# A change to a kernel

A Trainium2 kernel in raw Bass. Each change is traced through the code before it is run; then its result is given, and at the end why.

## The inputs

From the reference program:

~~~python
kernel_name = 'mk_decoder_preln_d2_seqx_r4_d5b6ad'
~~~

The reference program's inputs, by name, type and shape:

~~~text
x: float32 [4, 512, 256]
ctx_512: float32 [4, 1024, 128]
L0_attn_Wq: float32 [256, 256]
L0_attn_bq: float32 [256]
L0_attn_Wk: float32 [256, 256]
L0_attn_bk: float32 [256]
L0_attn_Wv: float32 [256, 256]
L0_attn_bv: float32 [256]
L0_xattn_Wk: float32 [256, 256]
L0_xattn_bk: float32 [256]
L0_xattn_Wq: float32 [256, 256]
L0_xattn_bq: float32 [256]
L0_xattn_Wv: float32 [256, 256]
L0_xattn_bv: float32 [256]
L0_xattn_Wck: float32 [128, 256]
L0_xattn_bck: float32 [256]
L0_xattn_Wcq: float32 [256, 256]
L0_xattn_bcq: float32 [256]
L0_xattn_Wcv: float32 [128, 256]
L0_xattn_bcv: float32 [256]
L0_xattn_Wp: float32 [256, 256]
L0_xattn_bp: float32 [256]
L0_ffn_weight: float32 [256, 256]
L0_ffn_bias: float32 [256]
L1_attn_W_qkv: float32 [256, 768]
L1_attn_b_qkv: float32 [768]
L1_attn_W_out: float32 [256, 256]
L1_attn_b_out: float32 [256]
L1_attn_w_sur: float32 [256]
L1_attn_b_sur: float32 []
L1_attn_threshold: float32 []
L1_xattn_ln1_g: float32 [256]
L1_xattn_ln1_b: float32 [256]
L1_xattn_ln2_g: float32 [256]
L1_xattn_ln2_b: float32 [256]
L1_xattn_a1_wq: float32 [16, 256, 32]
L1_xattn_a1_wk: float32 [16, 256, 32]
L1_xattn_a1_wv: float32 [16, 256, 32]
L1_xattn_a1_li1_w: float32 [512, 256]
L1_xattn_a1_li1_b: float32 [256]
L1_xattn_a1_lnx_g: float32 [256]
L1_xattn_a1_lnx_b: float32 [256]
L1_xattn_a1_lny_g: float32 [256]
L1_xattn_a1_lny_b: float32 [256]
L1_xattn_a1_ln3_g: float32 [256]
L1_xattn_a1_ln3_b: float32 [256]
L1_xattn_a1_li2_w: float32 [256, 1024]
L1_xattn_a1_li2_b: float32 [1024]
L1_xattn_a1_li3_w: float32 [1024, 256]
L1_xattn_a1_li3_b: float32 [256]
L1_xattn_a2_wq: float32 [16, 256, 32]
L1_xattn_a2_wk: float32 [16, 128, 32]
L1_xattn_a2_wv: float32 [16, 128, 32]
L1_xattn_a2_li1_w: float32 [512, 256]
L1_xattn_a2_li1_b: float32 [256]
L1_xattn_a2_lnx_g: float32 [256]
L1_xattn_a2_lnx_b: float32 [256]
L1_xattn_a2_lny_g: float32 [128]
L1_xattn_a2_lny_b: float32 [128]
L1_xattn_a2_ln3_g: float32 [256]
L1_xattn_a2_ln3_b: float32 [256]
L1_xattn_a2_li2_w: float32 [256, 1024]
L1_xattn_a2_li2_b: float32 [1024]
L1_xattn_a2_li3_w: float32 [1024, 256]
L1_xattn_a2_li3_b: float32 [256]
L1_ffn_Wg: float32 [256, 8]
L1_ffn_bg: float32 [8]
L1_ffn_W1: float32 [8, 256, 1024]
L1_ffn_b1: float32 [8, 1024]
L1_ffn_W2: float32 [8, 1024, 256]
L1_ffn_b2: float32 [8, 256]
~~~

## The kernel

This version passes the check below. Parts that the changes do not touch are left out, as marked.

~~~python
from contextlib import ExitStack, contextmanager
import concourse.bass as bass
from concourse import mybir
F32 = mybir.dt.float32
BF16 = mybir.dt.bfloat16
U32 = mybir.dt.uint32
ALU = mybir.AluOpType
ACT = mybir.ActivationFunctionType
AX = mybir.AxisListType
P = 128
B, T, C = 4, 512, 256
TC, CC = 1024, 128
QT, KT, CT = T // P, C // P, TC // P
H, J = 16, 4
HG, W = H // J, 32
D16 = C // H
BANK = 512
EPS = 1e-5
BIG, FAR = 1e30, 2e9
F = 4 * C
FT = F // P
NE = 8
# ... lines 23 to 27 left out
        ctx.enter_context(nc.allow_non_contiguous_dma(reason="bias vectors to columns, once"))
        psum = ctx.enter_context(nc.psum_tensor("psum", [P, 8, BANK], F32))
        x5 = nc.dram_tensor("x_after_layers", [B, P, QT, C], F32, kind="Internal").ap()
        ident = ctx.enter_context(nc.sbuf_tensor("ident", [P, P], F32))
        nhalf = ctx.enter_context(nc.sbuf_tensor("nhalf", [P, QT * QT], F32))
# ... lines 33 to 40 left out
def stage(nc, tag, *names):
    with ExitStack() as s:
        sems = [s.enter_context(nc.semaphore(f"{tag}_{n}")) for n in names]
        with nc.Block() as block:
            yield (block, *sems)
        nums = sorted(x.num for x in sems)
        while nums:
            n = next((i for i, v in enumerate(nums) if v != nums[0] + i), len(nums))
            nc.all_engine_barrier(sems_to_clear=range(nums[0], nums[0] + n))
            nums = nums[n:]
def chained(eng, sem):
    count = [0]
    def then(ins):
        count[0] += 1
        ins.then_inc(sem, 1)
        eng.wait_ge(sem, count[0])
    return then
def norm_stats(nc, tag, src, stats, mv, rstd, eps_var, nhalf, n, sems):
    chain, var_ready, rstd_ready = sems
    def on_vector(dve, then, i=0, src=src, row=None):
# ... lines 61 to 74 left out
    def on_pool(pool, i=0):
        pool.wait_ge(var_ready, i + 1)
        pool.tensor_tensor(rstd[:, 0:n], eps_var[:, 0:n], nhalf[:, 0:n], ALU.pow).then_inc(rstd_ready, 1)
    return on_vector, on_pool
def decoder_layers(nc, es, dram, x5, psum, ident, nhalf, b1c):
    def sb(name, shape, dt=F32):
        return es.enter_context(nc.sbuf_tensor(name, shape, dt))
# ... lines 82 to 101 left out
    rows = sb("rows", [P, 11, C])
    R = {n: rows[:, i, :] for i, n in enumerate(
# ... lines 104 to 107 left out
    Ccol, at, column_of = {}, 0, {}
# ... lines 109 to 131 left out
    stats, mv = sb("stats", [P, CT, 6]), sb("mv", [P, CT, 2])
    eps_var, rstd = sb("eps_var", [P, CT]), sb("rstd", [P, CT])
# ... lines 134 to 137 left out
    V = vbig[:, 0:QT * H * W].rearrange("p (k n) -> p k n", k=QT)
# ... lines 139 to 265 left out
        then(dve.tensor_reduce(amax, s3, AX.X, ALU.max, apply_absolute_value=True))
# ... lines 267 to 286 left out
        def _(dve):
            then = chained(dve, dc)
            then(dve.tensor_tensor(colB[:, 0, :], colB[:, 0, :], colB[:, 1, :], ALU.add))
            quantise(dve, then, xa[:, 0:KT, :], KT, xo[:, 0:KT, :], xh[:, 0:KT, :],
                     work[:, 0:KT * C].rearrange("p (t n) -> p t n", t=KT), amax[:, 0:16], scale[:, 0:16], rscale[:, 0:16])
            dve.sem_inc(quant, 1)
        @block.tensor
        def _(pe):
            pe.transpose(psum[:, KT, 0:n_cols], vectors, ident[0:n_cols, 0:n_cols])
            pe.transpose(psum[:, KT + 1, 0:NE * FT], expert_biases, ident[0:NE * FT, 0:NE * FT])
            pe.wait_ge(quant, 1)
            for n in range(KT):
                for k in range(KT):
                    last = pe.transpose(psum[:, k, n * P:(n + 1) * P], xa[:, n, k * P:(k + 1) * P], ident[:, :])
            last.then_inc(turned, 1)
        @block.scalar
        def _(act):
            act.wait_ge(turned, 1)
            act.copy(wC[:, :, :], psum[:, 0:KT, 0:C])
            act.copy(cols[:, 0:n_cols], psum[:, KT, 0:n_cols])
            act.copy(b1c[:, :, :].rearrange("p e f -> p (e f)"), psum[:, KT + 1, 0:NE * FT])
    def keep_running(pe, times, bank, at=3 * P):
        for _ in range(times):
# ... lines 310 to 313 left out
        jobs, before, loading = first or ((), None, None)
# ... lines 315 to 322 left out
                def _(sp):
                    loading(sp)
            @block.gpsimd
            def _(pool):
                if before is not None:
                    before(pool, chained(pool, pc))
                    pool.sem_inc(prepared, 1)
                for i in range(len(passes)):
                    on_pool(pool, i)
# ... lines 332 to 406 left out
    def products(tag, jobs, before=None, start_wait=None, storing=None):
        on = {"act": [j for j in jobs if j[0] == "act"], "dve": [j for j in jobs if j[0] == "dve"]}
# ... lines 409 to 415 left out
            def _(pe):
                if start_wait is not None:
                    pe.wait_ge(*start_wait)
                for i, (_e, pairs, n, _f) in enumerate(jobs):
                    if i >= 8:
                        e, count = place[i - 8]
                        pe.wait_ge(free[e], count)
                    for k, (lhsT, rhs) in enumerate(pairs):
                        last = pe.matmul(psum[:, i % 8, 0:n], lhsT, rhs, start=(k == 0),
                                         stop=(k == len(pairs) - 1))
                    last.then_inc(summed, 1)
# ... lines 427 to 432 left out
            def _(act):
                evacuate(act, "act")
            @block.vector
            def _(dve):
                if before is not None:
                    dve.wait_ge(prepared, 1)
                evacuate(dve, "dve")
            @block.gpsimd
            def _(pool):
                if before is not None:
                    before(pool, chained(pool, pc))
                    pool.sem_inc(prepared, 1)
            if storing is not None:
                @block.sync
                def _(sp):
                    for t in range(QT):
                        sp.wait_ge(dve_free, t + 1)
                        storing(sp, t).then_inc(stored, 16)
                    sp.wait_ge(stored, 16 * QT)
# ... lines 452 to 474 left out
        at = turn_at[0] + 1 + 4
# ... lines 476 to 486 left out
        kts, halves, scale = n_keys // P, n_keys // BANK, W ** -0.5
        order = list(range(kts))[::-1] if anti else list(range(kts))
# ... lines 489 to 511 left out
        for i, (kind, g, u) in enumerate(events):
# ... lines 513 to 523 left out
        before = list(range(n_before))
        early, during = spread_events(turn_at, kts)
        in_a_quad, since, asked = 3 if terms is None else 2, 0, 0
        then_event = []
        for kind, _g, _h in jobs[len(first):]:
# ... lines 529 to 534 left out
        at = nm * W // 2
        found, at = scr[:, at:at + 2 * nm], at + 2 * nm
# ... lines 537 to 793 left out
    def narrow_heads(tag, q, k, v, V, n_keys, QTg, KTg, MQ, MK, causal=False, add=None):
        (wq, bq, srcQ), (wk, bk, srcK), wv = q, k, v
        kts, halves, scale = n_keys // P, n_keys // BANK, D16 ** -0.5
# ... lines 797 to 814 left out
        for i, (kind, g, u) in enumerate(events):
# ... lines 816 to 822 left out
        before = list(range(n_before))
        early, during = spread_events(turn_at, kts)
        in_a_quad, since, asked = 3, 0, 0
        then_event = []
        for kind, _g, _h in jobs[len(first):]:
# ... lines 828 to 854 left out
        with stage(nc, tag, "projected", "taken", "split_by_pool", "stored", "placed_a", "placed_b", "measured", "freed",
# ... lines 856 to 879 left out
            def _(pe):
# ... lines 881 to 901 left out
                def event(i):
# ... lines 903 to 912 left out
                    if kind == "quad":
# ... lines 914 to 919 left out
                        for j in range(J):
                            r = W * j
                            last = pe.matmul(psum[:, 4 + j, 0:n], QTg[r:r + W, g, t * P:(t + 1) * P],
                                             KTg[r:r + W, g, h * BANK:h * BANK + n], start=not causal, stop=True,
                                             skip_group_check=True)
# ... lines 925 to 932 left out
                    pe.matmul(ring(i)[:, 0:n], MQ[0:ROWS, g % 2, j, t * P:(t + 1) * P],
                              MK[0:ROWS, g % 2, j, h * BANK:h * BANK + n], start=not causal, stop=True,
                              skip_group_check=True).then_inc(measured, 1)
# ... lines 936 to 1022 left out
            def _(pool):
# ... lines 1024 to 1030 left out
                if causal:
                    for n, (g, kt) in enumerate(steps):
                        for p in range(2):
# ... lines 1034 to 1036 left out
                            pool.affine_select(d, d, [[0, 2], [1, P]], ALU.is_ge, 0.0, base=0,
                                               channel_multiplier=-1).then_inc(masked, 1)
# ... lines 1039 to 1100 left out
    def divide(dve, then, g, spread_in, divided, g0=0, add=None):
# ... lines 1102 to 1111 left out
    e.Ccol, e.R, e.ROWS, e.V, e.Vc, e.add_rows, e.amax = \
        Ccol, R, ROWS, V, Vc, add_rows, amax
    e.whole_heads, e.stack, e.colQK, e.nhalf, e.minus_one = whole_heads, stack, colQK, nhalf, minus_one
# ... lines 1115 to 1117 left out
    e.dram, e.hT, e.ident, e.into_rows, e.load_qkv = \
# ... lines 1119 to 1121 left out
    e.mv, e.eps_var, e.rstd = mv, eps_var, rstd
# ... lines 1123 to 1126 left out
    e.parts2, e.prob, e.products, e.psum,  e.quantise, e.stats, e.hide_below = \
# ... lines 1128 to 1136 left out
    e.w_li2, e.w_li3, e.w_sur, e.work, e.x, e.x5, e.xT = \
# ... lines 1138 to 1140 left out
    with nc.Fori(0, B, hint_back_edge=True) as b:
# ... lines 1142 to 1144 left out
        def _(sp):
            sp.wait_ge(slot_loaded[0], 48)
            sp.wait_ge(rows_in, 32)
def batch(e, b):
    nc, dram, psum, R, Ccol, ident = e.nc, e.dram, e.psum, e.R, e.Ccol, e.ident
    x, xh, xa, xo, xT, yT2, yT = e.x, e.xh, e.xa, e.xo, e.xT, e.yT2, e.yT
    one = bass.ds(b, 1)
# ... lines 1152 to 1174 left out
    x5 = e.x5[one].rearrange("o p t c -> p (o t) c")
# ... lines 1176 to 1181 left out
def twice_normed(e, first, gain, turns):
    nc, psum, ident, x, xh, xa = e.nc, e.psum, e.ident, e.x, e.xh, e.xa
    stats, mv, eps_var, rstd = e.stats, e.mv, e.eps_var, e.rstd
# ... lines 1185 to 1187 left out
    with stage(nc, "Do", "prepared", "joined", "added", "dc", "var_ready", "rstd_ready", "normed", "turned") as (
# ... lines 1189 to 1205 left out
        def _(act):
            for h in range(2):
                act.wait_ge(turned, h + 1)
                for target, g, b_ in turns:
                    for k in range(KT):
                        act.activation(target[:, k, h * N:(h + 1) * N], psum[:, h, k * N:(k + 1) * N], ACT.Identity,
                                       bias=b_[:, k:k + 1], scale=g[:, k:k + 1])
        @block.gpsimd
        def _(pool):
            for t in range(QT):
                pool.tensor_tensor(x[:, t, :], x[:, t, :], row, ALU.add).then_inc(prepared, 1)
            for h in range(2):
                s = slice(2 * h, 2 * h + 2)
                for i in range(2):
                    pool.wait_ge(var_ready, 2 * h + i + 1)
                    pool.tensor_tensor(rstd[:, s], eps_var[:, s], e.nhalf[:, 0:2], ALU.pow).then_inc(rstd_ready, 1)
        @block.vector
        def _(dve):
# ... lines 1224 to 1250 left out
            def normalise(h):
                dve.wait_ge(rstd_ready, 2 * h + 2)
                for t in HALVES[h]:
                    dve.tensor_scalar(xh[:, t, :], xa[:, t, :], mv[:, t, 0:1], rstd[:, t:t + 1],
                                      ALU.subtract, ALU.mult).then_inc(normed, 1)
# ... lines 1256 to 1265 left out
def mlp_unit(e, i, target, storing=None, then_norms=None, following=None):
    nc, psum, ident, R, Ccol = e.nc, e.psum, e.ident, e.R, e.Ccol
    a = f"L1_xattn_a{i}_"
    w_li1, xo, xa, xh, xT, hT, yT = e.w_li1[i - 1], e.xo, e.xa, e.xh, e.xT, e.hT, e.yT
    stats, mv, eps_var, rstd = e.stats, e.mv, e.eps_var, e.rstd
# ... lines 1271 to 1284 left out
    with stage(nc, f"u{i}", "prepared", "joined", "added", "dc", "var_ready", "rstd_ready", "normed", "turned", "xT_in",
# ... lines 1286 to 1308 left out
        def _(pe):
# ... lines 1310 to 1316 left out
            def turn(h, round_, bank):
                pe.wait_ge(normed, QT * round_ + 2 * h + 2)
                for k in range(KT):
                    for t in HALVES[h]:
                        c = k * N + t % 2 * P
                        last = pe.transpose(psum[:, bank, c:c + P], xh[:, t, k * P:(k + 1) * P], ident[:, :])
                last.then_inc(turned, 1)
# ... lines 1324 to 1417 left out
        def _(dve):
# ... lines 1419 to 1431 left out
            def normalise(n, h, src):
                dve.wait_ge(rstd_ready, n)
                for t in HALVES[h]:
                    dve.tensor_scalar(xh[:, t, :], src[:, t, :], mv[:, t, 0:1], rstd[:, t:t + 1],
                                      ALU.subtract, ALU.mult).then_inc(normed, 1)
# ... lines 1437 to 1475 left out
def beginning(e, affine):
    nc, psum, ident, x, xh, xT = e.nc, e.psum, e.ident, e.x, e.xh, e.xT
# ... lines 1478 to 1481 left out
    stats = e.scr[:, 0:6 * QT].rearrange("p (t s) -> p t s", s=6)
    mv = e.scr[:, 32:32 + 2 * QT].rearrange("p (t s) -> p t s", s=2)
    eps_var, rstd = e.scr[:, 48:48 + QT], e.scr[:, 64:64 + QT]
    parts = [(t, n0, n) for t in range(QT) for n0, n in ((0, 2 * C), (2 * C, C))]
    with stage(nc, "front", "dc", "var_ready", "rstd_ready", "normed", "turned", "xT_in", "summed", "taken",
# ... lines 1487 to 1518 left out
        def _(act):
            act.wait_ge(raw_turned, 1)
            act.copy(cT.rearrange("p k (a n) -> p (k a) n", n=BANK), psum[:, 6:8, :]).then_inc(raw_in, 1)
            for h in range(2):
                act.wait_ge(turned, h + 1)
                act.copy(xT[:, :, h * N:(h + 1) * N], psum[:, h, :].rearrange("p (k n) -> p k n", k=KT)).then_inc(xT_in, 1)
            act.wait_ge(cn_turned, 1)
            act.activation(cnT.rearrange("p k (a n) -> p (k a) n", n=BANK), psum[:, 6:8, :], ACT.Identity,
                           bias=affine[1][:, 0:1], scale=affine[0][:, 0:1])
        @block.gpsimd
        def _(pool):
            for h in range(2):
                s = slice(2 * h, 2 * h + 2)
                pool.wait_ge(var_ready, h + 1)
                pool.tensor_tensor(rstd[:, s], eps_var[:, s], e.nhalf[:, 0:2], ALU.pow).then_inc(rstd_ready, 1)
            pool.wait_ge(var_ready, 3)
            pool.tensor_tensor(e.rstd[:, 0:CT], e.eps_var[:, 0:CT], e.nhalf[:, 0:CT], ALU.pow).then_inc(rstd_ready, 1)
        @block.vector
        def _(dve):
            then = chained(dve, dc)
            def variance(h):
# ... lines 1540 to 1546 left out
                dve.tensor_scalar(eps_var[:, s], mv[:, s, 1], EPS, None, ALU.add).then_inc(var_ready, 1)
            def normalise(h):
                dve.wait_ge(rstd_ready, h + 1)
                for t in HALVES[h]:
                    dve.tensor_scalar(xh[:, t, :], x[:, t, :], mv[:, t, 0:1], rstd[:, t:t + 1],
                                      ALU.subtract, ALU.mult).then_inc(normed, 1)
# ... lines 1553 to 1556 left out
            def normalise_context(t):
                if t == 0:
                    dve.wait_ge(rstd_ready, 3)
                dve.tensor_scalar(cn[:, t, :], context[:, t, :], e.mv[:, t, 0:1], e.rstd[:, t:t + 1],
                                  ALU.subtract, ALU.mult).then_inc(cn_made, 1)
# ... lines 1562 to 1572 left out
            dve.tensor_scalar(e.eps_var[:, 0:CT], e.mv[:, 0:CT, 1], EPS, None, ALU.add).then_inc(var_ready, 1)
# ... lines 1574 to 1579 left out
def landmark_attention(e):
    nc, psum, x, ident = e.nc, e.psum, e.x, e.ident
# ... lines 1582 to 1591 left out
    with stage(nc, "Asm", "maxed", "exped", "dc", "soft", "turned", "copied", "lm", "lm_in", "k2",
# ... lines 1593 to 1597 left out
        def _(sp):
            e.load_kv(sp)
# ... lines 1600 to 1627 left out
        def _(act):
            act.wait_ge(maxed, 1)
            for t in range(QT):
                for i in range(2):
                    c = 2 * t + i
                    act.activation(half(t, i), half(t, i), ACT.Exp, bias=mxq[:, c:c + 1],
                                   accum_out=sums[:, c:c + 1]).then_inc(exped, 1)
            act.wait_ge(turned, 1)
            act.copy(qkT, psum[:, 0:4, :]).then_inc(copied, 1)
            act.wait_ge(k2, 1)
            act.copy(k1T, psum[0:L, 6, 0:T]).then_inc(k1_in, 1)
        @block.tensor
        def _(pe):
# ... lines 1641 to 1655 left out
            pe.wait_ge(copied, 1)
# ... lines 1657 to 1684 left out
def fp6_linear(e, first):
    nc, psum, x, xh = e.nc, e.psum, e.x, e.xh
# ... lines 1687 to 1691 left out
    with stage(nc, "Cq", "dc", "quant", "turned", "projected", "taken") as (
            block, dc, quant, turned, projected, taken):
        @block.sync
        def _(sp):
            sp.wait_ge(taken, 2 * HG)
            sp.dma_start(e.a2_keys, e.work[:, 4096:8192]).then_inc(e.a2_stored, 16)
            sp.wait_ge(taken, len(jobs))
            sp.dma_start(e.a2_values, e.work[:, 0:4096]).then_inc(e.a2_stored, 16)
        @block.vector
        def _(dve):
            then = chained(dve, dc)
            e.quantise(dve, then, xh[:, :, :], QT, *sc, e.amax, e.scale, e.rscale)
            dve.sem_inc(quant, 1)
# ... lines 1705 to 1723 left out
        def _(act):
            for i, (kind, g, h) in enumerate(jobs):
                act.wait_ge(projected, i + 1)
                bank = psum[:, 2 + i % 4, :]
                if kind == "v":
                    act.copy(values[:, g, :], bank).then_inc(taken, 1)
                    continue
                act.copy(keys[:, g, h * BANK:(h + 1) * BANK], bank).then_inc(taken, 1)
            act.wait_ge(turned, 1)
            act.copy(e.xT[:, :, :], psum[:, 0:KT, :])
    return e.into_rows(x, x, e.xT, e.wC), e.add_rows(x, e.R["L0_ffn_bias"]), None
def hyperbolic_attention(e, first):
    nc, psum, x, V, ident, xo, xT = e.nc, e.psum, e.x, e.V, e.ident, e.xo, e.xT
# ... lines 1737 to 1747 left out
    with stage(nc, "De", "qk_summed", "v_summed", "raw_in", "squared", "zeros", "dc", "imp_in", "least", "rooted", "exped",
# ... lines 1749 to 1777 left out
        def _(dve):
# ... lines 1779 to 1821 left out
            dve.wait_ge(zeros, 2)
# ... lines 1823 to 1852 left out
        def _(sp):
            e.load_qkv(sp, 1)
        @block.gpsimd
        def _(pool):
            pool.wait_ge(e.a2_stored, 16 * 2)
            for i in range(2):
                pool.memset(wide[i][:, :, :, D16:W], 0.0).then_inc(zeros, 1)
            pool.memset(V[:, :, :].rearrange("p t (h w) -> p (t h) w", w=W)[:, :, D16:W], 1.0)
            pool.wait_ge(mapped, 1)
            pool.wait_ge(zeros, 2)
# ... lines 1863 to 1874 left out
    NU = len(units)
# ... lines 1876 to 1892 left out
    with stage(nc, "Da", "scored", "over", "wready", "wready_pool", "logged", "rooted", "summed", "far", "squared", "negated", "exped", "masked", "turned",
# ... lines 1894 to 1897 left out
        def _(pe):
            def score(q):
# ... lines 1900 to 1903 left out
                for j in range(J):
                    pe.matmul(psum[:, j, t * P:n], e.identb[:, :], e.hide_below[:, :], start=True, stop=False,
                              skip_group_check=True)
                for j in range(J):
                    r = W * j
                    last = pe.matmul(psum[:, j, 0:n], QS[r:r + W, g, t * P:n], KS[r:r + W, g, 0:n], start=False, stop=True,
                                     skip_group_check=True)
                last.then_inc(scored, 1)
            def turn(i):
                _q, g, t, j0, nj = units[i]
                pe.wait_ge(masked, i + 1)
                if i:
                    pe.wait_ge(copied_a, i)
                    pe.wait_ge(copied_b, two_banks[i - 1])
                for b in range(block_of(i)):
                    last = pe.transpose(psum[:, 4 + b // 4, (b % 4) * P:(b % 4 + 1) * P],
                                        weight[i % SLOTS][:, b * P:(b + 1) * P], ident[:, :])
                last.then_inc(turned, 1)
            def weigh(i):
# ... lines 1923 to 1927 left out
                for k in range(t + 1):
                    for jj in range(nj):
                        b, r = jj * (t + 1) + k, W * (j0 + jj)
                        last = pe.matmul(psum[r:r + W, 6 + g % 2, t * P:(t + 1) * P], V[:, k, g * P + r:g * P + r + W],
                                         turned_w[i % 2][:, b * P:(b + 1) * P], start=(k == 0), stop=(k == t),
                                         skip_group_check=True)
# ... lines 1934 to 2003 left out
        def _(act):
            act.preload_act_table_set("natural_log_exp_and_others")
            def log_of_square(i):
# ... lines 2007 to 2011 left out
                act.activation(w_, w_, ACT.Ln, bias=e.minus_one[:, :]).then_inc(logged, 1)
            def root(i):
                act.wait_ge(logged, i + 1)
# ... lines 2015 to 2029 left out
            def copy_second(i):
# ... lines 2031 to 2036 left out
                act.copy(turned_w[i % 2][:, T:n], psum[:, 5, 0:n - T]).then_inc(copied_b, 1)
# ... lines 2038 to 2049 left out
        def _(pool):
# ... lines 2051 to 2064 left out
            def cut(i):
# ... lines 2066 to 2068 left out
                pool.affine_select(d, d, [[0, nj], [-1, P]], ALU.is_ge, 0.0, base=0,
                                   channel_multiplier=1).then_inc(masked, 1)
# ... lines 2071 to 2076 left out
                if 0 <= i - 2 < NU:
                    cut(i - 2)
    jobs = []
    for t in range(QT):
        pairs = [(e.yT[:, g, t * P:(t + 1) * P], e.wDo[:, g, :]) for g in range(HG)]
        def f(eng, bank, t=t):
            return eng.scalar_tensor_tensor(x[:, t, :], bank, spike[:, t:t + 1], x[:, t, :], ALU.mult, ALU.add)
        jobs.append((pairs, f))
    return jobs, e.R["L1_attn_b_out"], None
NTL, TL = B * T * 2 // 256 + NE - 1, 256
def mixture(nc, es, dram, x5, out, psum, ident, nhalf, b1c):
# ... lines 2088 to 2103 stand in the diff
    combT = sb("combT", [NE, NT * P])
    lg, ex, top = sb("lg", [P, NT, NE]), sb("ex", [P, NT, NE]), sb("top", [P, NT, NE])
    idx, idf = sb("idx", [P, NT, NE], U32), sb("idf", [P, NT, NE])
    iota, hot = sb("iota", [P, NE]), sb("hot", [P, 2, NT, NE])
    chosen = sb("chosen", [P, NE, NT])
    before_me, all_ones = sb("before_me", [P, P]), sb("all_ones", [P, P])
    restart, totals, running = sb("restart", [P, NE, NT]), sb("totals", [P, NE, NT]), sb("running", [P, NE, NT])
    place, picked = sb("place", [P, NE, NT]), sb("picked", [P, NT, NE])
    count_u, counted = sb("count_u", [P, 24], U32), sb("counted", [P, 24])
    full, tiles_of = sb("full", [P, NE, NE]), sb("tiles_of", [P, 3, NE])
    due, sched_f, sched = sb("due", [P, 24, NE]), sb("sched_f", [P, 24]), sb("sched", [P, 24], U32)
    pos_f, pos = sb("pos_f", [P, 2, NT]), sb("pos", [P, 2, NT], U32)
# ... lines 2116 to 2201 stand in the diff
        def _(dve):
            then = chained(dve, dc)
            wide = [P, NT, NE]
            mxr, sm_ = col[:, 0, :], col[:, 1, :]
            then(dve.tensor_reduce(mxr, lg[:, :, :], AX.X, ALU.max))
            dve.tensor_tensor(lg[:, :, :], lg[:, :, :], mxr.unsqueeze(2).to_broadcast(wide), ALU.subtract).then_inc(ready, 1)
            dve.wait_ge(exped, 1)
            then(dve.tensor_reduce(sm_, ex[:, :, :], AX.X, ALU.add))
            then(dve.reciprocal(sm_, sm_))
            then(dve.tensor_tensor(ex[:, :, :], ex[:, :, :], sm_.unsqueeze(2).to_broadcast(wide), ALU.mult))
            for t in range(NT):
                ins = dve.max(top[:, t, :], ex[:, t, :])
            then(ins)
            for t in range(NT):
                ins = dve.max_index(idx[:, t, :], top[:, t, :], ex[:, t, :])
            then(ins)
            then(dve.tensor_copy(idf[:, :, :], idx[:, :, :]))
            for i in range(2):
                ins = dve.tensor_tensor(hot[:, i, :, :], iota[:, :].unsqueeze(1).to_broadcast(wide),
                                        idf[:, :, i].unsqueeze(2).to_broadcast(wide), ALU.is_equal)
            then(ins)
            dve.tensor_tensor(chosen[:, :, :].rearrange("p e t -> p t e"), hot[:, 0, :, :], hot[:, 1, :, :],
                              ALU.max).then_inc(mixed, 1)
            then(dve.tensor_tensor(mxr, top[:, :, 0], top[:, :, 1], ALU.add))
# ... lines 2226 to 2231 stand in the diff
            dve.tensor_tensor(comb[:, :, :], comb[:, :, :], picked[:, :, :], ALU.add).then_inc(mixed, 1)
            dve.wait_ge(ranked, 1)
            flat = lambda v: v.rearrange("p e t -> p (e t)")
            then(dve.tensor_copy(flat(totals[:, :, :]), psum[:, 7, 0:NE * NT]))
            then(dve.tensor_tensor_scan(flat(running[:, :, :]), flat(restart[:, :, :]), flat(totals[:, :, :]), 0.0,
                                        ALU.mult, ALU.add))
            square = [P, NE, NE]
            then(dve.tensor_scalar(idf[:, 0, :], iota[:, :], float(TL), None, ALU.mult))
            then(dve.tensor_tensor(full[:, :, :], running[:, :, NT - 1].unsqueeze(2).to_broadcast(square),
                                   idf[:, 0, :].unsqueeze(1).to_broadcast(square), ALU.is_gt))
            then(dve.tensor_reduce(tiles_of[:, 0, :], full[:, :, :], AX.X, ALU.add))
# ... lines 2243 to 2258 left out
            dve.tensor_copy(pos[:, :, :], pos_f[:, :, :]).then_inc(placed, 1)
            for t in range(NT):
                dve.wait_ge(biased, t + 1)
                dve.tensor_tensor(xs[:, t, :], psum[:, 4 + t % 2, 0:C], xs[:, t, :], ALU.add).then_inc(crow, 1)
        @block.scalar
        def _(act):
            act.wait_ge(ready, 1)
            act.activation(ex[:, :, :], lg[:, :, :], ACT.Exp).then_inc(exped, 1)
            for i in range(4):
                act.wait_ge(turned, i + 1)
                act.copy(combT[:, i * T:(i + 1) * T], psum[0:NE, i, :]).then_inc(exped, 1)
        @block.tensor
        def _(pe):
# ... lines 2272 to 2281 left out
            for t in range(NT):
                pe.wait_ge(exped, 2 + t // QT)
                if t >= 2:
                    pe.wait_ge(crow, t - 1)
                pe.matmul(psum[:, 4 + t % 2, 0:C], combT[:, t * P:(t + 1) * P], b2s[:, :], start=True,
                          stop=True).then_inc(biased, 1)
        @block.gpsimd
        def _(pool):
            pool.wait_ge(placed, 1)
            pool.wait_ge(cleared, n_cleared)
# ... lines 2292 to 2301 stand in the diff
                e_ = sp.value_load(sched[0:1, t:t + 1], min_val=0, max_val=NE - 1)
                one = bass.ds(e_, 1)
                sp.dma_start(w1[:, t % WS, :, :], dram["L1_ffn_W1"][one].rearrange("o (k p) n -> p (o k) n", p=P)).then_inc(w_in[t % WS], 16)
# ... lines 2305 to 2327 stand in the diff
                pe.wait_ge(x_in[t % XS], 16 * (t // XS + 1))
                if t >= 2:
                    pe.wait_ge(turned_in, t - 1)
                for k in range(KT):
                    for a in range(halves):
                        last = pe.transpose(psum[:, 6 + t % 2, k * TL + a * P:k * TL + (a + 1) * P],
                                            xg[:, t % XS, a, k * P:(k + 1) * P], ident[:, :])
                last.then_inc(turned, 1)
            def rise(t):
                pe.wait_ge(turned_in, t + 1)
                pe.wait_ge(w_in[t % WS], 32 * (t // WS + 1))
                for f in range(FT):
                    m = t * FT // 2 + f // 2
                    if m >= 4 and f % 2 == 0:
                        pe.wait_ge(acted, m - 3)
                    for k in range(KT):
                        last = pe.matmul(psum[:, m % 4, (f % 2) * TL:(f % 2 + 1) * TL], w1[:, t % WS, k, f * P:(f + 1) * P],
                                         xgT[:, t % 2, k, :], start=(f % 2 == 0 and k == 0), stop=(k == KT - 1),
                                         skip_group_check=True)
                    if f % 2:
                        last.then_inc(up, 1)
            def fall(t):
                pe.wait_ge(acted, (t + 1) * FT // 2)
                for a in range(halves):
                    if t >= 1:
                        pe.wait_ge(yready, (t - 1) * halves + a + 1)
# ... lines 2354 to 2356 left out
                    last.then_inc(down, 1)
# ... lines 2358 to 2365 left out
        def _(act):
            for t in range(NTL):
                e_ = act.value_load(sched[0:1, t:t + 1], min_val=0, max_val=NE - 1)
                for f in range(FT):
                    m = t * FT // 2 + f // 2
                    if f % 2 == 0:
                        act.wait_ge(up, m + 1)
                        if f == 0 and t >= 2:
                            act.wait_ge(down, halves * (t - 1))
                    bias = b1c[:, bass.ds(e_, 1), f:f + 1].rearrange("p a b -> p (a b)")
                    ins = act.activation(hid[:, t % 2, f, :], psum[:, m % 4, (f % 2) * TL:(f % 2 + 1) * TL],
# ... lines 2377 to 2382 stand in the diff
                dve.wait_ge(turned, t + 1)
                if t >= 2:
                    dve.wait_ge(up, FT // 2 * (t - 1))
                dve.tensor_copy(xgT[:, t % 2, :, :].rearrange("p k n -> p (k n)"), psum[:, 6 + t % 2, :]).then_inc(turned_in, 1)
            take_rows(0)
            for t in range(NTL):
                if t + 1 < NTL:
                    take_rows(t + 1)
# ... lines 2391 to 2426 stand in the diff
    import concourse.bacc as _bacc
    from concourse.bass_utils import run_bass_kernel_spmd as _run
    nc = _bacc.Bacc("TRN2", target_bir_lowering=False, num_devices=1)
    arrays, dram = {}, {}
    for name, a in inputs.items():
        a = _np.ascontiguousarray(a)
        if name in SCALARS:
            a = a.reshape(1)
        arrays[f"in_{name}"] = a
        dram[name] = nc.dram_tensor(f"in_{name}", a.shape, mybir.dt.from_np(a.dtype), kind="ExternalInput").ap()
    out = nc.dram_tensor("out_0", (B, T, C), F32, kind="ExternalOutput").ap()
# ... lines 2438 to 2440 left out
~~~

## The check

Each version is built for the chip and then run in the instruction-level simulator with its race detector on. The run must end, and the outputs must be finite and agree with the reference within bounds. A version can fail by a data race, a semaphore race, a deadlock, NaN or inf, wrong values, a read of memory that it has not written, or a refusal by the build. The simulator fills memory that was never written with NaN and refuses most reads of bytes that still belong to an earlier tile.

## Change 1, to the kernel above

~~~diff
--- before.py
+++ after.py
@@ -2088,16 +2088,16 @@
     def sb(name, shape, dt=F32):
         return es.enter_context(nc.sbuf_tensor(name, shape, dt))
     NT = B * QT
-    WS, XS, GS = 3, 3, 8
-    x_sorted = nc.dram_tensor("x_by_expert", [NTL * TL, C], F32, kind="Internal").ap()
-    y_sorted = nc.dram_tensor("y_by_expert", [NTL * TL, C], F32, kind="Internal").ap()
-    xs, xn = sb("xs", [P, NT, C]), sb("xn", [P, NT, C])
+    WS, XS = 3, 4
+    ROW, HALF = C + 2, NTL * TL // P // 2
+    x_sorted = nc.dram_tensor("x_by_expert", [NTL * TL, ROW], F32, kind="Internal").ap()
+    y_rows = nc.dram_tensor("y_by_row", [2 * NT * P + P * HALF, C], F32, kind="Internal").ap()
+    xs, xn = sb("xs", [P, NT, C]), [sb(f"xn{i}", [P, NT, ROW]) for i in range(2)]
     xTall = sb("xTall", [P, KT, NT * P])
     hid = sb("hid", [P, 2, FT, TL])
     w1, w2 = sb("ew1", [P, WS, KT, F]), sb("ew2", [P, WS, FT, C])
-    xg, xgT = sb("xg", [P, XS, TL // P, C]), sb("xgT", [P, 2, KT, TL])
+    xg, xgT = sb("xg", [P, XS, TL // P, ROW]), sb("xgT", [P, 2, KT, TL])
     yg = sb("yg", [P, 2, TL // P, C])
-    got = sb("got", [P, GS, C])
     b2s = sb("b2s", [NE, C])
     wg, bg = sb("wg", [P, KT, NE]), sb("bg", [P, NE])
     comb = sb("comb", [P, NT, NE])
@@ -2116,86 +2116,110 @@
     col = sb("col", [P, 4, NT])
     stats, mv = sb("mstats", [P, NT, 6]), sb("mmv", [P, NT, 2])
     eps_var, rstd = sb("mev", [P, NT]), sb("mrstd", [P, NT])
+    flat_w1 = w1[:, :, :, :].rearrange("p s k n -> p (s k n)")
+    blank = flat_w1[:, 0:HALF * ROW].rearrange("p (r n) -> p r n", n=ROW)
+    back = (xTall[:, :, :].rearrange("p k n -> p (k n)").rearrange("p (t c) -> p t c", c=C),
+            flat_w1[:, 0:NT * C].rearrange("p (t c) -> p t c", c=C))
     w_in = [es.enter_context(nc.semaphore(f"expert_weights_in{i}")) for i in range(WS)]
     x_in = [es.enter_context(nc.semaphore(f"expert_rows_in{i}")) for i in range(XS)]
     y_out = [es.enter_context(nc.semaphore(f"expert_rows_out{i}")) for i in range(2)]
+    batch_in = [es.enter_context(nc.semaphore(f"batch_in{b}")) for b in range(B)]
+    both_back = [es.enter_context(nc.semaphore(f"both_back{b}")) for b in range(B)]
     cleared = es.enter_context(nc.semaphore("sorted_cleared"))
     sent = es.enter_context(nc.semaphore("rows_sorted"))
-    with stage(nc, "mi", "in_", "zeroed") as (block, in_, zeroed):
+    with stage(nc, "mn", "in_", "ones_in", "blank_in", "counts_in", "dc", "var_ready", "rstd_ready", "normed", "turned", "copied",
+               "gated") as (
+            block, in_, ones_in, blank_in, counts_in, dc, var_ready, rstd_ready, normed, turned, copied, gated):
         @block.sync
         def _(sp):
-            sp.dma_start(xs[:, :, :].rearrange("p (b t) c -> p b t c", b=B), x5.rearrange("b p t c -> p b t c")).then_inc(in_, 16)
+            for b in range(B):
+                sp.dma_start(xs[:, b * QT:(b + 1) * QT, :], x5[b]).then_inc(batch_in[b], 16)
             sp.dma_start(wg[:, :, :], dram["L1_ffn_Wg"].rearrange("(k p) n -> p k n", p=P)).then_inc(in_, 16)
             sp.dma_start(bg[:, :], dram["L1_ffn_bg"].partition_broadcast(P)).then_inc(in_, 16)
             sp.dma_start(b2s[:, :], dram["L1_ffn_b2"]).then_inc(in_, 16)
-            sp.wait_ge(in_, 16 * 4)
+            sp.wait_ge(in_, 16 * 3)
+        @block.gpsimd
+        def _(pool):
+            pool.memset(blank[:, :, 0:C + 1], 0.0)
+            pool.iota(blank[:, :, C + 1].bitcast(U32), [[1, HALF]], base=2 * NT * P, channel_multiplier=HALF).then_inc(blank_in, 1)
+            pool.iota(idx[:, 0, :], [[1, NE]], base=0, channel_multiplier=0)
+            pool.iota(count_u[:, :], [[1, 24]], base=0, channel_multiplier=0).then_inc(counts_in, 1)
+            for b in range(B):
+                pool.wait_ge(var_ready, b + 1)
+                tiles = slice(b * QT, (b + 1) * QT)
+                pool.tensor_tensor(rstd[:, tiles], eps_var[:, tiles], nhalf[:, tiles], ALU.pow).then_inc(rstd_ready, 1)
+            pool.wait_ge(ones_in, 1)
+            pool.affine_select(before_me[:, :], before_me[:, :], [[1, P]], ALU.is_gt, 0.0, base=0,
+                               channel_multiplier=-1)
+            for i in range(2):
+                pool.iota(xn[i][:, :, C + 1].bitcast(U32), [[P, NT]], base=i * NT * P, channel_multiplier=1)
         @block.vector
         def _(dve):
-            dve.memset(hid[:, :, :, :], 0.0).then_inc(zeroed, 1)
-            dve.memset(before_me[:, :], 1.0).then_inc(zeroed, 1)
+            then = chained(dve, dc)
+            def measure(b):
+                dve.wait_ge(batch_in[b], 16)
+                for t in range(b * QT, (b + 1) * QT):
+                    last = dve.bn_stats(stats[:, t, :], xs[:, t, :])
+                then(last)
+                for t in range(b * QT, (b + 1) * QT):
+                    last = dve.bn_aggr(mv[:, t, :], stats[:, t, :])
+                then(last)
+                tiles = slice(b * QT, (b + 1) * QT)
+                dve.tensor_scalar(eps_var[:, tiles], mv[:, tiles, 1], EPS, None, ALU.add).then_inc(var_ready, 1)
+            def normalise(b):
+                dve.wait_ge(rstd_ready, b + 1)
+                for t in range(b * QT, (b + 1) * QT):
+                    dve.tensor_scalar(xn[0][:, t, 0:C], xs[:, t, :], mv[:, t, 0:1], rstd[:, t:t + 1],
+                                      ALU.subtract, ALU.mult).then_inc(normed, 1)
+            dve.memset(before_me[:, :], 1.0).then_inc(ones_in, 1)
             dve.memset(all_ones[:, :], 1.0)
             dve.memset(restart[:, :, 1:NT], 1.0)
             dve.memset(restart[:, :, 0:1], 0.0)
+            measure(0)
+            for b in range(B):
+                if b + 1 < B:
+                    measure(b + 1)
+                normalise(b)
+            dve.wait_ge(counts_in, 1)
+            dve.tensor_copy(iota[:, :], idx[:, 0, :])
+            dve.tensor_copy(counted[:, :], count_u[:, :])
+            dve.wait_ge(in_, 16 * 3)
+            dve.wait_ge(gated, 1)
+            dve.tensor_tensor(lg[:, :, :], psum[:, 6, 0:NT * NE].rearrange("p (t e) -> p t e", e=NE),
+                              bg[:, :].unsqueeze(1).to_broadcast([P, NT, NE]), ALU.add)
+        @block.tensor
+        def _(pe):
+            def turn(b):
+                if b >= 2:
+                    pe.wait_ge(copied, b - 1)
+                pe.wait_ge(normed, QT * (b + 1))
+                for t in range(QT):
+                    for k in range(KT):
+                        last = pe.transpose(psum[:, 2 * (b % 2) + k, t * P:(t + 1) * P],
+                                            xn[0][:, b * QT + t, k * P:(k + 1) * P], ident[:, :])
+                last.then_inc(turned, 1)
+            turn(0)
+            pe.wait_ge(in_, 16 * 3)
+            for b in range(B):
+                if b + 1 < B:
+                    turn(b + 1)
+                pe.wait_ge(copied, b + 1)
+                for tt in range(b * QT, (b + 1) * QT):
+                    for k in range(KT):
+                        last = pe.matmul(psum[:, 6, tt * NE:(tt + 1) * NE], xTall[:, k, tt * P:(tt + 1) * P], wg[:, k, :],
+                                         start=(tt == 0 and k == 0), stop=(k == KT - 1), skip_group_check=True)
+            last.then_inc(gated, 1)
         @block.scalar
         def _(act):
-            act.wait_ge(zeroed, 1)
-            zeros = hid[:, :, :, :].rearrange("p s f n -> p (s f n)")
-            rows = x_sorted.rearrange("(p r) c -> p (r c)", p=P)
-            at = 0
-            while at < NTL * TL * C // P:
-                n = min(2 * FT * TL, NTL * TL * C // P - at)
-                act.dma_start(rows[:, at:at + n], zeros[:, 0:n]).then_inc(cleared, 16)
-                at += n
-        @block.gpsimd
-        def _(pool):
-            pool.iota(idx[:, 0, :], [[1, NE]], base=0, channel_multiplier=0)
-            pool.iota(count_u[:, :], [[1, 24]], base=0, channel_multiplier=0)
-            pool.wait_ge(zeroed, 2)
-            pool.affine_select(before_me[:, :], before_me[:, :], [[1, P]], ALU.is_gt, 0.0, base=0,
-                               channel_multiplier=-1)
-    n_cleared = 16 * -(-(NTL * TL * C // P) // (2 * FT * TL))
-    with stage(nc, "mn", "dc", "var_ready", "rstd_ready", "normed", "turned", "copied", "gated", "logged") as (
-            block, dc, var_ready, rstd_ready, normed, turned, copied, gated, logged):
-        on_vector, on_pool = norm_stats(nc, "mn", xs, stats, mv, rstd, eps_var, nhalf, NT, (dc, var_ready, rstd_ready))
-        @block.gpsimd
-        def _(pool):
-            on_pool(pool)
-        @block.vector
-        def _(dve):
-            then = chained(dve, dc)
-            dve.tensor_copy(iota[:, :], idx[:, 0, :])
-            dve.tensor_copy(counted[:, :], count_u[:, :])
-            on_vector(dve, then)
-            for t in range(NT):
-                dve.tensor_scalar(xn[:, t, :], xs[:, t, :], mv[:, t, 0:1], rstd[:, t:t + 1],
-                                  ALU.subtract, ALU.mult).then_inc(normed, 1)
-            for t in range(NT):
-                dve.wait_ge(gated, t + 1)
-                dve.tensor_tensor(lg[:, t, :], psum[:, 6, t * NE:(t + 1) * NE], bg[:, :], ALU.add)
-        @block.tensor
-        def _(pe):
-            for b in range(B):
-                if b >= 2:
-                    pe.wait_ge(copied, b - 1)
-                for t in range(QT):
-                    tt = b * QT + t
-                    pe.wait_ge(normed, tt + 1)
-                    for k in range(KT):
-                        last = pe.transpose(psum[:, 2 * (b % 2) + k, t * P:(t + 1) * P],
-                                            xn[:, tt, k * P:(k + 1) * P], ident[:, :])
-                last.then_inc(turned, 1)
-            for tt in range(NT):
-                pe.wait_ge(copied, tt // QT + 1)
-                for k in range(KT):
-                    last = pe.matmul(psum[:, 6, tt * NE:(tt + 1) * NE], xTall[:, k, tt * P:(tt + 1) * P], wg[:, k, :],
-                                     start=(tt == 0 and k == 0), stop=(k == KT - 1), skip_group_check=True)
-                if tt == NT - 1:
-                    last.then_inc(gated, NT)
-        @block.scalar
-        def _(act):
+            act.wait_ge(blank_in, 1)
+            sorted_rows = x_sorted.rearrange("(p i r) c -> p i (r c)", p=P, i=2)
+            for i in range(2):
+                act.dma_start(sorted_rows[:, i, :], blank.rearrange("p r n -> p (r n)")).then_inc(cleared, 16)
             for b in range(B):
                 act.wait_ge(turned, b + 1)
                 act.copy(xTall[:, :, b * T:(b + 1) * T], psum[:, 2 * (b % 2):2 * (b % 2) + 2, :]).then_inc(copied, 1)
+                act.copy(xn[1][:, b * QT:(b + 1) * QT, 0:C], xn[0][:, b * QT:(b + 1) * QT, 0:C])
+    n_cleared = 32
     with stage(nc, "mg", "dc", "ready", "exped", "mixed", "turned", "crow", "biased", "ranked", "placed") as (
             block, dc, ready, exped, mixed, turned, crow, biased, ranked, placed):
         @block.vector
@@ -2226,6 +2250,7 @@
             then(dve.tensor_scalar(mxr, mxr, 1e-8, None, ALU.add))
             then(dve.reciprocal(mxr, mxr))
             for i in range(2):
+                dve.tensor_tensor(xn[i][:, :, C], top[:, :, i], mxr, ALU.mult)
                 then(dve.tensor_tensor(col[:, 2 + i, :], top[:, :, i], mxr, ALU.mult))
                 dst = comb if i == 0 else picked
                 then(dve.tensor_tensor(dst[:, :, :], hot[:, i, :, :], col[:, 2 + i, :].unsqueeze(2).to_broadcast(wide), ALU.mult))
@@ -2292,10 +2317,18 @@
             for t in range(NT):
                 for i in range(2):
                     pool.indirect_dma_start(out=x_sorted[:, :], out_offset=bass.IndirectOffsetOnAxis(
-                        ap=pos[:, i, t:t + 1], axis=0), in_=xn[:, t, :], in_offset=None).then_inc(sent, 16)
-    with stage(nc, "ex", "turned", "turned_in", "up", "acted", "down", "yready") as (
-            block, turned, turned_in, up, acted, down, yready):
+                        ap=pos[:, i, t:t + 1], axis=0), in_=xn[i][:, t, :], in_offset=None).then_inc(sent, 16)
+    with stage(nc, "ex", "turned", "turned_in", "up", "acted", "down", "yready", "added", "stored") as (
+            block, turned, turned_in, up, acted, down, yready, added, stored):
         halves = TL // P
+        def fetch_results(eng, i):
+            for b in range(B):
+                at = i * NT * P + b * T
+                eng.dma_start(back[i][:, b * QT:(b + 1) * QT, :],
+                              y_rows[at:at + T, :].rearrange("(t p) c -> p t c", p=P)).then_inc(both_back[b], 16)
+        def wait_for_results(eng):
+            for i in range(2):
+                eng.wait_ge(y_out[i], 16 * halves * ((NTL + 1 - i) // 2))
         @block.sync
         def _(sp):
             def weights(t):
@@ -2305,23 +2338,33 @@
                 sp.dma_start(w2[:, t % WS, :, :], dram["L1_ffn_W2"][one].rearrange("o (f p) n -> p (o f) n", p=P)).then_inc(w_in[t % WS], 16)
             def rows(t):
                 sp.dma_start(xg[:, t % XS, :, :], x_sorted[t * TL:(t + 1) * TL, :].rearrange("(p a) c -> p a c", a=halves)).then_inc(x_in[t % XS], 16)
-            def results(t):
-                sp.wait_ge(yready, halves * (t + 1))
-                sp.dma_start(y_sorted[t * TL:(t + 1) * TL, :].rearrange("(p a) c -> p a c", a=halves),
-                             yg[:, t % 2, :, :]).then_inc(y_out[t % 2], 16)
             for t in range(WS):
                 weights(t)
             sp.wait_ge(sent, 16 * 2 * NT)
             for t in range(XS):
                 rows(t)
-            for t in range(XS, NTL):
-                sp.wait_ge(turned, t - XS + 1)
-                rows(t)
+            for t in range(WS, NTL):
                 sp.wait_ge(down, halves * (t - WS + 1))
                 weights(t)
-                results(t - WS)
-            for t in range(NTL - WS, NTL):
-                results(t)
+                if t >= XS:
+                    sp.wait_ge(turned, t - XS + 1)
+                    sp.wait_ge(y_out[t % 2], 16 * halves * ((t - XS) // 2 + 1))
+                    rows(t)
+            wait_for_results(sp)
+            fetch_results(sp, 0)
+            ov = out.rearrange("b (t p) c -> b p t c", p=P)
+            for b in range(B):
+                sp.wait_ge(added, 2 * (b + 1))
+                sp.dma_start(ov[b], xs[:, b * QT:(b + 1) * QT, :]).then_inc(stored, 16)
+            sp.wait_ge(stored, 16 * B)
+        @block.gpsimd
+        def _(pool):
+            for t in range(NTL):
+                for a in range(halves):
+                    pool.wait_ge(yready, halves * t + a + 1)
+                    pool.indirect_dma_start(out=y_rows[:, :], out_offset=bass.IndirectOffsetOnAxis(
+                        ap=xg[:, t % XS, a, C + 1:C + 2].bitcast(U32), axis=0), in_=yg[:, t % 2, a, :],
+                        in_offset=None).then_inc(y_out[t % 2], 16)
         @block.tensor
         def _(pe):
             def turn(t):
@@ -2377,6 +2420,8 @@
                                          ACT.Gelu_apprx_tanh, bias=bias)
                     if f % 2:
                         ins.then_inc(acted, 1)
+            wait_for_results(act)
+            fetch_results(act, 1)
         @block.vector
         def _(dve):
             def take_rows(t):
@@ -2391,36 +2436,15 @@
                 for a in range(halves):
                     dve.wait_ge(down, halves * t + a + 1)
                     if t >= 2 and a == 0:
-                        dve.wait_ge(y_out[t % 2], 16 * (t // 2))
-                    dve.tensor_copy(yg[:, t % 2, a, :], psum[:, 4 + a, 0:C]).then_inc(yready, 1)
-    gathered = [es.enter_context(nc.semaphore(f"row_back{i}")) for i in range(GS)]
-    with stage(nc, "mo", "added", "stored") as (block, added, stored):
-        pairs = [(t, i) for t in range(NT) for i in range(2)]
-        @block.gpsimd
-        def _(pool):
-            for i in range(2):
-                pool.wait_ge(y_out[i], 16 * ((NTL + 1 - i) // 2))
-            for n, (t, i) in enumerate(pairs):
-                if n >= GS:
-                    pool.wait_ge(added, n - GS + 1)
-                pool.indirect_dma_start(out=got[:, n % GS, :], out_offset=None, in_=y_sorted[:, :],
-                                        in_offset=bass.IndirectOffsetOnAxis(ap=pos[:, i, t:t + 1], axis=0)).then_inc(
-                                            gathered[n % GS], 16)
-        @block.vector
-        def _(dve):
-            for n, (t, i) in enumerate(pairs):
-                dve.wait_ge(gathered[n % GS], 16 * (n // GS + 1))
-                if i:
-                    dve.wait_ge(added, n)
-                dve.scalar_tensor_tensor(xs[:, t, :], got[:, n % GS, :], col[:, 2 + i, t:t + 1], xs[:, t, :],
-                                         ALU.mult, ALU.add).then_inc(added, 1)
-        @block.sync
-        def _(sp):
-            ov = out.rearrange("b (t p) c -> p (b t) c", p=P)
-            for t in range(NT):
-                sp.wait_ge(added, 2 * (t + 1))
-                sp.dma_start(ov[:, t, :], xs[:, t, :]).then_inc(stored, 16)
-            sp.wait_ge(stored, 16 * NT)
+                        dve.wait_ge(y_out[t % 2], 16 * halves * (t // 2))
+                    dve.tensor_scalar(yg[:, t % 2, a, :], psum[:, 4 + a, 0:C], xg[:, t % XS, a, C:C + 1], None,
+                                      ALU.mult).then_inc(yready, 1)
+            for b in range(B):
+                dve.wait_ge(both_back[b], 32)
+                mine = xs[:, b * QT:(b + 1) * QT, :]
+                for i in range(2):
+                    dve.tensor_tensor(mine, mine, back[i][:, b * QT:(b + 1) * QT, :], ALU.add).then_inc(added, 1)
+                    dve.wait_ge(added, 2 * b + i + 1)
 SCALARS = ("L1_attn_b_sur", "L1_attn_threshold")
 def kernel(**inputs):
     import numpy as _np
~~~

### Trace

1. Hunks in order.
 - Allocations: `WS, XS = 3, 4`; `ROW = C + 2`, `HALF = NTL * TL // P // 2`; DRAM `x_sorted` widened, `y_rows` new; two `xn`; `xg` widened; `got` gone.
 - Aliases `blank` and `back[1]` over `w1`, `back[0]` over `xTall`; semaphores `batch_in`, `both_back`.
 - Stage "mi" merged into "mn": loads by batch, iotas, norm, gate in PSUM bank 6, blanking of `x_sorted`.
 - "mg": weight written to `xn[i][:, :, C]`; scatter takes `xn[i]`.
 - "ex": the pool scatters results, `sp` ring reordered, DVE scales by column C, `act` and `sp` fetch back.
 - "mo" removed; final adds and stores move into "ex".

2. Sizes. `NTL` = 4*512*2/256+7 = 23, so 5888 rows, 46 per partition, `HALF` = 23. `blank` needs 23*258 = 5934 of the 3*2*1024 = 6144 elements of `w1`. `back[1]` takes 4096 of them; `xTall` holds 2*2048 = 4096. SBUF growth is 16640 + 2112 - 8192 = 10560 bytes a partition; the printed large buffers come to about 165 KB against the roughly 208 KiB the Trainium skill gives for SBUF. What else is live is in left-out lines.

3. Is every byte of `blank` written before the DMA? The memset covers columns 0 to 256 and the iota column 257 for all 23 rows; the iota carries `blank_in`, and the DMA waits for it. A Q7 core finishes its share of one instruction before starting the next, and the instruction completes when all eight are done. The view `"(p i r) c -> p i (r c)"` has r = 5888/256 = 23, so both DMAs match 5934 elements. `cleared` reaches 32 = `n_cleared`.

4. Does `w1` get its weights while those DMAs still read it? The pool waits `cleared` in "mg" before its scatters, and the barrier ending "mg" precedes `weights(0)`. Closed.

5. Norm and turn in "mn". `batch_in[b]` is private to each load. `measure(b)` chains stats, then aggr, then `eps_var` with `var_ready`; the pool waits b+1 and `normalise(b)` waits `rstd_ready` b+1. `nhalf` has 16 columns, which suffice for `tiles` up to 12:16. PE waits `normed` 4, 8, 12, 16. Batch 2 reuses banks 0 and 1 after `copied` 1, batch 3 banks 2 and 3 after `copied` 2. PE emits `turn(1)` before waiting `copied` 1, which needs `turned` 1 and, ahead of it on ACT, `blank_in`, for which the pool waits on nothing: no cycle.

6. Gate matmuls in bank 6 interleave with transposes in banks 0 to 3. Only tt=0, k=0 starts and clears bank 6's bits; later columns overwrite first, then accumulate, since a clear covers a single bank. The last matmul increments `gated` once and DVE waits 1. `lg` has one PSUM input and a broadcast SBUF input, which is legal.

7. Does `act.copy(xn[1]...)` read unfinished `xn[0]`? ACT waited `turned` b+1, raised after PE waited `normed` for that batch. The pool's row-number iota writes only column 257; ACT and DVE write 0 to 255. The removed "mi" waits are replaced: `ones_in` guards `before_me`, `counts_in` the two iotas, `in_` 48 the three small loads.

8. Weight column: `xn[i][:, :, C]` gets `top * mxr` after the chained reciprocal. The next DVE op is chained and `placed` comes later on the same engine, so the pool's `placed` wait covers it. All 258 columns of both `xn` are written before the scatter. `sent` totals 512 = 16*2*16.

9. Row numbers: `xn[i]` carries i*2048 + 128t + p. `fetch_results` reads at i*2048 + b*512 with `"(t p) c -> p t c"`, the same order. Blank rows carry 4096 + 23p + r, at most 4096+2921+22 = 7039, inside 4096+2944 = 7040 rows. The numbers travel as raw bits through DMA only, so bitcasting fp32 storage to U32 loses nothing.

10. Could one scatter name a dump row twice, as the Trainium skill forbids? Row R carries 23*(R//46) + R%23, so R and R+23 may share it. One scatter covers R = 256t + 2p + a, a single parity; 23 is odd, so the twins fall in different values of a. Unique within a DMA.

11. Do the twins then collide across DMAs? Padding R and R+23 in one tile go out as a=0 and a=1, and the pool's wait on `yready` does not wait for the first DMA to land. Two unordered writes to one dump row are therefore possible, and the skill says DMAs on one queue are not ordered. The values are both y*0, and no fetch reads rows at or above 4096. The result cannot change; whether a detector resolves runtime row numbers is not shown. The earlier unordered scatters into `x_sorted` were disjoint by value, so they do not settle this point. A possible objection stays.

12. Ring of `xg`. t=4: `sp` waits `down` 4, `turned` 1 and `y_out[0]` 32, then overwrites slot 0; PE, the DVE scalar read and the scatter's offsets of tile 0 are all behind that. t=5 needs `y_out[1]` 32; t=22 needs `y_out[0]` 32*(18//2+1) = 320, tiles 0 to 18 even. Could tile t-2 supply part of that count? DVE at t-2 waits `y_out` 32*((t-2)//2) before raising `yready`, so t-4 has fully landed before t-2 issues. The sums identify completed tiles.

13. Deadlock? `rows(4)` needs tile 0 complete, which, with PE turning tile 1 first, needs `rows(0)`, `rows(1)`, `weights(0)` and `weights(1)`, all issued up front. In general `rows(t)` follows t-4 and `weights(t)` follows `down` of t-3; PE turns at most one tile ahead. Rows 0 to 3 are loaded up front, so turning ahead is supplied at each step.

14. `yg` reuse: t=2 waits 32, t=3 32, t=22 352, with two scatters per tile. The PSUM evacuation takes a fp32 pointer scalar from `xg`; PE's `x_in` wait reaches DVE through `turned` and `down`.

15. End: `wait_for_results` asks 32*12 = 384 and 32*11 = 352, the 12 even and 11 odd tiles. Every PE read of `w1` precedes its `down`, `yready` and scatter, so `act` may overwrite `w1`. `xTall` was last read in "mn". `both_back[b]` gets 16 from each queue and is waited at 32. Adds are serialised through `added`; stores wait 2(b+1), and `stored` ends at 64. Each `ov[b]` matches `[P, QT, C]`.

16. Weighing: the riskiest new access for values is the `xg` slot reuse, closed by `sp.wait_ge(y_out[t % 2], 16 * halves * ((t - XS) // 2 + 1))` with DVE's earlier wait. The one remaining doubt is the never-read dump rows written by two scatters in flight, which would appear as a data race only if runtime indices are compared. Every result path is ordered and indexed correctly, so a pass is the likelier forecast.

Verdict before the run: it passes the check (chance of passing: 76 in 100).

### Result

The version failed with a data race.

~~~text
RaceCondition: Single-core race (core 0)
WRITE(y_by_row) without proper synchronization with prior op WRITE(y_by_row) that updates expert_rows_out0 to 80, but this WRITE only waited on expert_rows_out0 >= 64 since its last clear or decrement (16 increments before that are not counted). Both are SDMA packets (numbered per (queue, engine) ring, over the whole run, in the order their producers registered them): prior is packet #40 on SWDGE queue 0 (qPoolDynamic) engine 10; current is packet #41 on SWDGE queue 0 (qPoolDynamic) engine 7: different SDMA engines of one queue, and nothing but a waited semaphore orders packets across engines. [cut]
Prior Instruction I-9755 :  PL DMACopy out=[dt.float32@y_by_row_set:[[256, 7040], [1, 256]]] in=[dt.float32@yg_set:[[1024, 128], [1, 256]], dt.uint32@xg_set+257:[[2064, 128], [1, 1]], R[Pool_last_index_9753]] queue=qPoolDynamic mode=Copy oob_is_err=True cce_op=AluOpType.bypass single_packet=False ant_dge_precooked=False  update:S[expert_rows_out0]+=16
Current Instruction I-9759 :  PL DMACopy out=[dt.float32@y_by_row_set:[[256, 7040], [1, 256]]] in=[dt.float32@yg_set+256:[[1024, 128], [1, 256]], dt.uint32@xg_set+515:[[2064, 128], [1, 1]], R[Pool_last_index_9757]] queue=qPoolDynamic mode=Copy oob_is_err=True cce_op=AluOpType.bypass single_packet=False ant_dge_precooked=False  update:S[expert_rows_out0]+=16
~~~

## Trying a fix

Step 11 found it: `expert_rows_out0` 80 against a waited 64 is tile 4's a=0 scatter, unwaited by a=1 (`xg_set+515`), both naming one dump row of `y_by_row`. Twins must lie tiles apart; the blanking view sets them 23 rows apart, adjacent tiles included.

~~~diff
--- before.py
+++ after.py
@@ -2213,5 +2213,5 @@
         def _(act):
             act.wait_ge(blank_in, 1)
-            sorted_rows = x_sorted.rearrange("(p i r) c -> p i (r c)", p=P, i=2)
+            sorted_rows = x_sorted.rearrange("(i p r) c -> p i (r c)", p=P, i=2)
             for i in range(2):
                 act.dma_start(sorted_rows[:, i, :], blank.rearrange("p r n -> p (r n)")).then_inc(cleared, 16)
~~~

Row R now carries 4096 + R mod 2944, so twins lie 2944 rows, 11 or 12 tiles, apart. DVE's `y_out` wait before tile t+2 orders tile t's scatters before them, and Pool inherits that through `yready`. Shapes, row count and both 5934-element blanking DMAs stay as they were. The remaining risk is a later fault hidden by this one, in the fetch back or final adds; steps 14 and 15 argue against it. Chance of passing: 88 in 100.

The patched version passed the check.

The pass confirms that the check no longer finds unordered writes to `y_by_row`, and that no later fault shows. The patch cures the fault for the check: it parts the twins by 2944 rows, adds no wait and gives up no overlap. That existing waits order the twins rests on the recount, since the run names no rows. The patched version was not run on a chip.

## Why change 1 failed

The rule is the message's: only a waited semaphore orders packets across engines, and the Trainium skill's DMA page agrees. Before the change, `results(t)` sent each tile by a plain DMA to its own rows of `y_sorted`, padding included, so two results never shared a destination. The clash should not change the output: `fetch_results` reads only rows below 4096, so whichever write lands last is discarded (not run).

On a chip. Only the checker objects to this; by the code and the pages no harm to the result on a chip follows (not run).

The trace in hindsight. Step 11 reached the fault: "Two unordered writes to one dump row are therefore possible". It added that "whether a detector resolves runtime row numbers is not shown", and step 16 then set the fault aside, because the rows are never read and a race would appear "only if runtime indices are compared".

The stated check fails a data race as such, and does not ask whether the bytes are read later. The trace's own numbers already met that: same DRAM row, two DMAs, and between them a wait on `yready` that says nothing of landing. The ranking should have put this certain lack of order above an unproved hope about the detector.

Step 11 was also too narrow, since twins may straddle tiles. Rows 241 and 264, where both stay padding, both carry 4096 + 126, in tile 0 (a=1) and tile 1 (a=0), on different `y_out` semaphores. No wait orders that pair in the failing version (not run). A wait between the two scatters of a tile would have missed it; the patched version separates those rows too. Step 10, uniqueness within one DMA, and the sums of steps 2, 12 and 15 hold on recount.

To carry over. When an indirect scatter sends padding to dump rows, check that the row numbers are unique across all scatters that can be in flight together, not only within one. Two unordered writes to one DRAM row are a race for this checker even where nothing reads the row.
